# A change to a kernel

A Trainium2 kernel in raw Bass. Each change is traced through the code before it is run; then its result is given, and at the end why.

## The inputs

From the reference program:

~~~python
kernel_name = 'mk_decoder_preln_d2_seqx_r8_617a9c'
~~~

The reference program's inputs, by name, type and shape:

~~~text
x: float32 [8, 256, 128]
ctx_1024: float32 [8, 256, 128]
mask_SxS2_ik0: int32 [256, 256]
L0_attn_A_real: float32 [128]
L0_attn_A_imag: float32 [128]
L0_attn_B: float32 [128, 128]
L0_attn_C: float32 [128, 128]
L0_xattn_Wq: float32 [128, 128]
L0_xattn_bq: float32 [128]
L0_xattn_Wk: float32 [128, 128]
L0_xattn_bk: float32 [128]
L0_xattn_Wv: float32 [128, 128]
L0_xattn_bv: float32 [128]
L0_xattn_Wo: float32 [128, 128]
L0_xattn_bo: float32 [128]
L0_ffn_Wg: float32 [128, 128]
L0_ffn_bg: float32 [128]
L0_ffn_We: float32 [8, 128, 128]
L0_ffn_be: float32 [8, 128]
L1_attn_bv_q: float32 [128]
L1_attn_bv_k: float32 [128]
L1_attn_bv_v: float32 [128]
L1_xattn_Wq: float32 [128, 128]
L1_xattn_bq: float32 [128]
L1_xattn_Wk: float32 [128, 128]
L1_xattn_bk: float32 [128]
L1_xattn_Wv: float32 [128, 128]
L1_xattn_bv: float32 [128]
L1_xattn_Wo: float32 [128, 128]
L1_xattn_bo: float32 [128]
L1_ffn_Wg: float32 [8, 128]
L1_ffn_W1: float32 [8, 256, 128]
L1_ffn_W2: float32 [8, 128, 256]
L1_ffn_W3: float32 [8, 256, 128]
~~~

## The kernel

This version passes the check below. Parts that the changes do not touch are left out, as marked.

~~~python
from contextlib import ExitStack
import concourse.bass as bass
from concourse import mybir
ALU = mybir.AluOpType
ACT = mybir.ActivationFunctionType
AX = mybir.AxisListType
F32 = mybir.dt.float32
BF16 = mybir.dt.bfloat16
I32 = mybir.dt.int32
P = 128
B, S, D = 8, 256, 128
NT = B * S // P
H, HD = 16, 8
E = 8
# ... lines 15 to 60 left out
def decoder(nc, a, out):
    ctx = ExitStack()
    with ctx:
        def sb(name, shape, dt=F32):
            return ctx.enter_context(nc.sbuf_tensor(name, shape, dt))
        def sem(name):
            return ctx.enter_context(nc.semaphore(name))
# ... lines 68 to 71 left out
        score_ps = [bank(f"score_ps{i}") for i in range(2)]
        st_ps = [bank(f"st_ps{i}") for i in range(2)]
        pv_ps = bank("pv_ps")
        work_ps = [bank(f"work_ps{i}") for i in range(3)]
        lane_ps, o_ps, t_ps = work_ps[0:2], pv_ps, work_ps[2]
        quad_ps = [o_ps, t_ps]
        banks = score_ps + st_ps
        def turn_bank(i):
            return (lane_ps + score_ps)[i % 4]
        ident = sb("ident", [P, P])
# ... lines 82 to 106 left out
        wg_pad = sb("wg_pad", [P, 248])
# ... lines 108 to 116 left out
        x_all = sb("x_all", [P, NT, D])
        z6 = sb("z6", [P, NT, D])
# ... lines 119 to 131 left out
        ctx_in = ring("ctx_in", 2, [P, 2, D])
# ... lines 133 to 146 left out
        probs_all = sb("probs_all", [P, 24, S])
        probs = [probs_all[:, 2 * i:2 * i + 2, :] for i in range(12)]
        oT_all = sb("oT_all", [P, 8, S])
        onum, orec = sb("onum", [P, 2, H, 9]), sb("orec", [P, 2, H])
        att, attT = ring("att", 2, [P, 2, D]), ring("attT", 2, [P, S])
        lexp = ring("lexp", 2, [P, 2, D])
# ... lines 153 to 160 left out
        ytmp = ring("ytmp", 2, [P, 2, D])
        zv = ring("zv", 2, [P, 2, D])
# ... lines 163 to 167 left out
        stmp = probs_all[:, 2, :]
        wg_nat = probs_all[0:E, 3, 0:P]
        row_parts = probs_all[0:1, 9:12, :].rearrange("p a n -> p (a n)").bitcast(BF16)[:, 0:9 * P].rearrange(
            "p (s a n) -> p s a n", s=3, a=3)
        row_rest = probs_all[0:1, 13:15, :].rearrange("p a n -> p (a n)")[:, 0:3 * P].rearrange("p (a n) -> p a n", a=3)
        svrow, svs = probs_all[0:1, 4, 0:P], probs_all[0:1, 4, P:S]
        qk_perm = probs_all[0:1, 7:9, :].rearrange("p a (b n) -> p (a b) n", b=2)
        qk_rows = probs_all[0:1, 5:7, :].rearrange("p a (b n) -> p (a b) n", b=2)
        stk_f = stk_all[:, :, :].rearrange("p a n -> p (a n)").bitcast(F32)
        w1T, w3T, w2T = (stk_f[:, 2 * E * P * i:2 * E * P * (i + 1)].rearrange("p (a n) -> p a n", n=P) for i in range(3))
        zT6 = oT_all[:, :, :].rearrange("p a (b n) -> p (a b) n", n=P)
        xgT = z_all[:, :, :].rearrange("p a (b n) -> p (a b) n", n=P)
        xg = probs_all[:, 16:24, :].rearrange("p a (b n) -> p (a b) n", n=P)
# ... lines 181 to 189 left out
        probs_b = probs_all[:, :, :].rearrange("p a n -> p (a n)").bitcast(BF16)
# ... lines 191 to 195 left out
        idpair = sb("idpair", [16, 32 * E])
        idrows = sb("idrows", [16, E, 16], I32)
        ids = sb("ids", [P, 2 * E], I32)
        wslot = sb("wslot", [P, 2 * E])
# ... lines 200 to 207 stand in the diff
        kscr = [dram(f"kscr{i}", (SPLITS, P, S), BF16) for i in range(3)]
        qscr = [dram(f"qscr{i}", (SPLITS, P, S), BF16) for i in range(3)]
# ... lines 210 to 216 stand in the diff
        act_setup, setup_ps, setup_act = sem("act_setup"), sem("setup_ps"), sem("setup_act")
        small_ps, small_read = sem("small_ps"), sem("small_read")
        mask_ready, maskT_psum, mbias_ready = sem("mask_ready"), sem("maskT_psum"), sem("mbias_ready")
        dve_chain = sem("dve_chain")
# ... lines 221 to 250 left out
        rows_out = sem("rows_out")
        zT6_psum, zT6_ready = sem("zT6_psum"), sem("zT6_ready")
        pick_ready, pick_psum = sem("pick_ready"), sem("pick_psum")
        nm_ready, gate_exp = sem("nm_ready"), sem("gate_exp")
        cnt_ready, tot_psum = sem("cnt_ready"), sem("tot_psum")
        moe_turned, moe_wT = sem("moe_turned"), sem("moe_wT")
        hot_low_ready = sem("hot_low_ready")
# ... lines 258 to 269 stand in the diff
                eng.wait_ge(s, v)
        def head_at(h):
            return 64 * (h // 8), h % 8
        def quad_head(q, j):
# ... lines 274 to 287 left out
                ([nat[:, i, :] for i in range(0, 4)], wT[:, 0:4, :]),
                ([nat[:, i, :] for i in range(4, 8)], wT[:, 4:8, :])]
        turn_moe = []
        for src, dst in ((w1n, w1T), (w3n, w3T)):
# ... lines 292 to 298 stand in the diff
            return a[n].rearrange("(o n) -> o n", o=1)
        def col_of(n):
            return a[n].rearrange("(n o) -> n o", o=1)
        N_SMALL = 13
        @block.sync
        def _(sp):
# ... lines 305 to 326 left out
            def store_parts(src_parts, scr, plan, stored):
                slot = 0
                for run in plan:
                    n = len(run)
                    src = src_parts[:, run[0]:run[0] + 1, :].to_broadcast([P, n, S]) if run[0] == run[-1] else \
# ... lines 332 to 358 left out
            def hot_load(b):
                sp.wait_ge(hot_stored, 16 * (b + 1))
                wait(sp, zm_ready, 4 * b)
                sp.dma_start(hotw[:, :, :].rearrange("p e n -> p (e n)"),
                             hotscr[b % 2].rearrange("e n -> (e n)").rearrange("(o n) -> o n", o=1).to_broadcast([P, E * S])
# ... lines 364 to 369 left out
            for step in range(FIRST, END):
# ... lines 371 to 391 left out
                if step == AT["moe_load"]:
                    sp.wait_ge(y_psum[NSSM], B)
                    sp.wait_ge(y_psum[NFF], 2 * B)
# ... lines 395 to 402 stand in the diff
            sp.dma_start(out.rearrange("b (t p) d -> p (b t) d", p=P), x_all[:, :, :]).then_inc(rows_out, 16)
            sp.wait_ge(idrows_ready, 1)
            sp.dma_start(idscr.rearrange("e (h l) -> h e l", l=16), idrows[:, :, :]).then_inc(ids_stored, 16)
# ... lines 406 to 415 stand in the diff
            def step_(ins):
                n[0] += 1
                ins.then_inc(pool_step, 1)
                pool.wait_ge(pool_step, n[0])
            ts, tt = pool.tensor_scalar, pool.tensor_tensor
            step_(pool.memset(ident[:, :], 0.0))
            step_(pool.affine_select(out=ident[:, :], in_=ident[:, :], compare_op=ALU.not_equal, fill=1.0,
# ... lines 423 to 426 left out
            pool.memset(wg_pad[:, :], 0.0).then_inc(pool_const, 1)
            pool.tensor_copy(identb[:, :], ident[:, :])
# ... lines 429 to 454 left out
            def constants_moe():
# ... lines 456 to 466 left out
                step_(pool.tensor_copy(below[:, :].rearrange("p (c e) -> p c e", e=E),
                                       emask[:, :].unsqueeze(1).to_broadcast([P, NT, E])))
# ... lines 469 to 474 left out
            def norm(i, b):
                pool.wait_ge(ln_stats[i], b + 1)
                ts(shift[:, i, b, :], mean_of(i, b), -1.0, None, ALU.mult)
                step_(ts(var_eps[:, i, b, :], mv_all[:, i, b, :, 1], 1e-5, None, ALU.add))
# ... lines 479 to 508 left out
            def masked_part(b):
# ... lines 510 to 512 left out
                tt(em[b % 2][:, :, :, :], mvx[b % 2][:, :, :, :],
                   emx[b % 2][:, :, :].unsqueeze(3).to_broadcast([P, 2, H, 9]), ALU.mult).then_inc(em_ready, 1)
            def add_experts(b):
                pool.wait_ge(relu_done, b + 1)
                tt(xs(b), xs(b), ytmp[b % 2][:, :, :], ALU.add).then_inc(x_ready[NFF], 1)
            def sign_norm(b):
                pool.wait_ge(ln_stats[NSG], b + 1)
                step_(ts(var_eps[:, NSG, b, :], mv_all[:, NSG, b, :, 1], 1e-5, None, ALU.add))
# ... lines 521 to 528 left out
                tt(zv[b % 2][:, :, :], z_sg[b % 2][:, :, :], svb[:, :].unsqueeze(1).to_broadcast([P, 2, P]), ALU.mult)
            def sign_weights(b):
                pool.wait_ge(tanh_done, b + 1)
                step_(ts(aw[b % 2][:, :], aw[b % 2][:, :], 1.0, None, ALU.add))
                tt(aw[b % 2][:, :], aw[b % 2][:, :], halfmask[:, :], ALU.mult).then_inc(aw_ready, 1)
            for step in range(FIRST, END):
# ... lines 535 to 555 left out
                    sign_weights(b)
                for b in due(step, AT["moe_norm"], B):
                    norm(NMOE, b)
                if step == AT["constants"]:
# ... lines 560 to 595 stand in the diff
                return act.activation(o, i, ACT.Copy)
            for i, n in enumerate(("L0_xattn_bq", "L1_xattn_bq", "L0_xattn_bk", "L1_xattn_bk")):
                act.dma_start(qk_rows[:, i, :], row_of(n)).then_inc(ld_small, 16)
            act.dma_start(svrow, row_of("L1_attn_bv_v")).then_inc(ld_small, 16)
# ... lines 600 to 604 left out
            def turned(i):
# ... lines 606 to 611 left out
                copy(dst, src).then_inc(setup_act, 1)
# ... lines 613 to 616 left out
            copy(qk_perm.rearrange("p k (d h) -> p k h d", d=HD), qk_rows.rearrange("p k (h d) -> p k h d", d=HD))
            act.activation(svs, svrow, ACT.Sign).then_inc(act_setup, 1)
            turned(2)
            def norm_apply(i, b, o):
                act.wait_ge(ln_rstd[i], b + 1)
                for t in range(2):
                    ins = act.activation(o[:, t, :], xs(b)[:, t, :], ACT.Identity, bias=shift[:, i, b, t:t + 1],
                                         scale=inv_root[:, i, b, t:t + 1])
                ins.then_inc(z_ready[i], 1)
            def z_turned(i, b, o, ps):
                act.wait_ge(zT_psum[i], b + 1)
                copy(o, ps).then_inc(zT_ready[i], 1)
            def context_turned(b):
                act.wait_ge(ctxT_psum, b + 1)
                copy(ctxT[:, b, :], spot("ctx_turn")).then_inc(ctxT_ready, 1)
            def keys(k):
# ... lines 633 to 637 left out
                copy(columns_of(vx[k % 4], 0, HD),
                     spot("kv_mm")[:, S:2 * S].rearrange("p (t h d) -> p t h d", h=H, d=HD)).then_inc(v_ready, 1)
            def masked_values(b):
                act.wait_ge(mv_psum, b + 1)
                wait(act, em_ready, b - 1)
                copy(mvx[b % 2][:, :, :, :], spot("mv_mm")[:, 0:2 * H * 9]).then_inc(mv_ready, 1)
# ... lines 644 to 648 left out
            def maxima_turned(k):
# ... lines 650 to 652 left out
                copy(mT[k % 2][:, :], spot("max_turn")[0:48, :]).then_inc(m_copied, 1)
            def masked_exp(b):
                act.wait_ge(m_neg, b + 1)
                act.activation(emx[b % 2][:, :, :], emx[b % 2][:, :, :], ACT.Exp).then_inc(emx_ready, 1)
            def exps(n):
# ... lines 658 to 660 left out
                act.activation(probs[n % 12][:, :, :], st_ps[n % 2][:, :], ACT.Exp, scale=SCALE).then_inc(exp_done, 1)
            def evacuate(n):
                act.wait_ge(pv_done, 2 * n + 2)
                copy(oT_all[:, n % 8, :], pv_ps[:, 0:S]).then_inc(o_evac, 1)
            def attention_turned(k):
# ... lines 666 to 668 left out
                copy(attT[k % 2][:, :], spot("att_turn")).then_inc(attT_ready, 1)
            def logits(b):
                act.wait_ge(lg_psum, b + 1)
                wait(act, hot_ready, b - 1)
                copy(lexp[b % 2][:, :, :], spot("ff_logit")).then_inc(lg_copied, 1)
            def logit_exps(b):
                act.wait_ge(lg_max, b + 1)
                wait(act, lg_exp, b)
                for t in range(2):
                    ins = act.activation(ejunk[:, t, :], lexp[b % 2][:, t, :], ACT.Exp,
                                         bias=lmax[b % 2][:, 2 + t:3 + t], accum_out=lmax[b % 2][:, 4 + t:5 + t])
                ins.then_inc(lg_exp, 1)
            def hot_turned(b):
# ... lines 682 to 684 left out
                copy(hotT[b % 2][0:E, :], spot("ff_hturn")[0:E, :])
                copy(hotTb[b % 2][:, :], spot("ff_hturn")[0:E, :]).then_inc(hotT_ready, 1)
            def gated_experts(b):
# ... lines 688 to 690 left out
                for t in range(2):
                    ins = act.activation(ytmp[b % 2][:, t, :], spot("ff_expert")[:, P * t:P * t + P], ACT.Relu,
                                         scale=lmax[b % 2][:, 6 + t:7 + t])
                ins.then_inc(relu_done, 1)
            def signs(b):
# ... lines 696 to 698 left out
                act.activation(qb[b % 2][:, :], spot("sg_turn"), ACT.Sign, scale=sgn[:, 2:3]).then_inc(zT_ready[NSG], 1)
            def tanhs(b):
                act.wait_ge(sg_psum, b + 1)
                wait(act, y_psum[NSG], b - 1)
                act.activation(aw[b % 2][:, :], spot("sg_score")[:, 0:384], ACT.Tanh,
                               scale=2.0 / float(D) ** 0.5).then_inc(tanh_done, 1)
# ... lines 705 to 762 left out
            for j in range(4):
                act.wait_ge(zT6_psum, j + 1)
                copy(zT6[:, 4 * j:4 * j + 4, :], banks[j][:, :]).then_inc(zT6_ready, 1)
            act.wait_ge(nm_ready, 1)
            act.activation(ex[:, :], sc[:, :], ACT.Exp, bias=g[:, 2:3]).then_inc(gate_exp, 1)
            for i in range(len(turn_moe)):
                act.wait_ge(moe_turned, i + 1)
# ... lines 770 to 791 stand in the diff
            tr = nc.tensor.transpose
            pe.wait_ge(pool_const, 1)
            for i, ld, n in ((0, ld_ssm, 32), (1, ld_qk, 64), (2, ld_vo, 64)):
                pe.wait_ge(ld, n)
                for k, s in enumerate(turn[i][0]):
                    ins = tr(banks[i][:, P * k:P * k + P], s, ident[:, :])
                ins.then_inc(setup_ps, 1)
            for t in range(2):
                tr(pv_ps[:, P * t:P * t + P], ident[:, :], ident[:, :])
            pe.wait_ge(ld_small, 16 * N_SMALL)
            pe.wait_ge(act_setup, 1)
            tr(work_ps[2][:, S:S + E], wg_nat, ident[0:E, 0:E])
            for i in range(4):
                mm(work_ps[2][:, S + E + i:S + E + i + 1], qk_perm[:, i, :], ones[0:1, 0:1], start=True, stop=True)
            mm(work_ps[2][:, 384:512], ones[0:1, :], svs, start=True, stop=True)
            pe.wait_ge(setup_act, 3)
            for l in range(2):
                ins = mm(work_ps[2][0:1, P * l:P * l + P], cols[:, CV + l:CV + l + 1], wT[:, WO + l, :], start=True, stop=True)
# ... lines 810 to 817 left out
            def z_turn(i, b, z, item):
                pe.wait_ge(z_ready[i], b + 1)
                ps = take(item, zT_ready[i], b + 1)
                for t in range(2):
                    ins = tr(ps[:, P * t:P * t + P], z[:, t, :], ident[:, :])
                ins.then_inc(zT_psum[i], 1)
            def drive(b):
                pe.wait_ge(zT_ready[NSSM], b + 1)
                ps = take("ssm_drive", wa_ready, b + 1)
                mm(ps[:, :], wT[:, SB, :], zT_ssm[b % 2], start=True, stop=True).then_inc(w_psum, 1)
            def read_state(b):
                pe.wait_ge(h_ready, b + 1)
                ps = take("ssm_read", x_ready[NSSM], b + 1)
                for t in range(2):
                    y = ps[:, P * t:P * t + P]
                    for i in range(2):
                        ins = mm(y, ha[b % 2][:, i, P * t:P * t + P], wT[:, SC, :], start=(i == 0), stop=(i == 1))
                ins.then_inc(y_psum[NSSM], 1)
            def context_turn(b):
                pe.wait_ge(ctx_ld[b % 2], 16 * (b // 2 + 1))
                ps = take("ctx_turn", ctxT_ready, b + 1)
                for t in range(2):
                    ins = tr(ps[:, P * t:P * t + P], ctx_in[b % 2][:, t, :], ident[:, :])
                ins.then_inc(ctxT_psum, 1)
            def keys(k):
# ... lines 843 to 845 left out
                mm(ps[:, 0:S], wT[:, WK + l, :], ctxT[:, b, :], start=True, stop=True)
                for t in range(2):
                    ins = mm(ps[:, S + P * t:S + P * t + P], ctxT[:, b, P * t:P * t + P], wT[:, WV + l, :],
                             start=True, stop=True)
                ins.then_inc(kv_psum, 1)
            def masked_values(b):
# ... lines 852 to 854 left out
                for qt in range(2):
                    for kt in range(2):
                        ins = mm(ps[:, 144 * qt:144 * qt + 144].rearrange("p (h d) -> p h d", d=9),
# ... lines 858 to 860 left out
            def queries(k):
# ... lines 862 to 864 left out
                mm(ps[:, :], wT[:, WQ + l, :], zT_q[k % 2], start=True, stop=True).then_inc(q_psum, 1)
            def score_tile(n):
# ... lines 867 to 871 left out
                for i in range(2):
                    r0, t = head_at(2 * pair + i)
                    ins = mm(score_ps[n % 2][:, S * i:S * i + S], qst[k % 3][r0:r0 + MROW, t, P * qt:P * qt + P],
                             kst[k % 3][r0:r0 + MROW, t, :], start=True, stop=True)
                ins.then_inc(s_psum, 1)
            def max_turn(k):
                pe.wait_ge(m_split, k + 1)
                ps = take("max_turn", m_copied, k + 1)
                for t in range(2):
                    ins = mm(ps[0:48, P * t:P * t + P], mparts[k % 2][:, t, :], identb[:, :], start=True, stop=True)
                ins.then_inc(mT_psum, 1)
            def st_bias(n):
                wait(pe, exp_done, n - 1)
                mm(st_ps[n % 2][:, :], identb[:, :], mbias[:, n % 2, :].unsqueeze(1).to_broadcast([P, 2, S]),
                   start=True, stop=False)
            def st_tile(n):
# ... lines 888 to 894 left out
                for i in range(2):
                    r0, t = head_at(quad_head(s // 4, 2 * (s % 4 // 2) + i))
                    ins = mm(st_ps[n % 2][:, S * i:S * i + S], kst[k % 3][r0:r0 + KROWS, t, P * kt:P * kt + P],
                             qst[k % 3][r0:r0 + KROWS, t, :], start=not masked, stop=(not masked or i == 1))
                ins.then_inc(st_psum, 1)
            def values(n):
# ... lines 901 to 907 left out
                for kt in range(2):
                    for j in range(4):
                        h = quad_head(q, j)
                        ins = mm(pv_ps[32 * j:32 * j + 18, 0:S], vx[k % 4][:, kt, 18 * h - 9 * i:18 * h - 9 * i + 18],
# ... lines 912 to 914 left out
            def turn_out(k):
                pe.wait_ge(o_evac, 2 * k + 2)
                ps = take("out_turn", norm_done, k + 1)
                for t in range(2):
                    for o in range(2):
                        c = S * t + P * o
                        ins = tr(ps[:, c:c + P], oT_all[:, 2 * (k % 4) + o, P * t:P * t + P], ident[:, :])
                ins.then_inc(t_psum, 1)
            def turn_attention(k):
                pe.wait_ge(norm_done, k + 1)
                ps = take("att_turn", attT_ready, k + 1)
                for t in range(2):
                    ins = tr(ps[:, P * t:P * t + P], att[k % 2][:, t, :], ident[:, :])
                ins.then_inc(attT_psum, 1)
            def project(ps, lhs, w, brow):
                mm(ps[:, :], ones3[:, :], rows3[:, brow, :].unsqueeze(1).to_broadcast([P, 2, P]), start=True, stop=False)
                for t in range(2):
                    ins = mm(ps[:, P * t:P * t + P], lhs[:, P * t:P * t + P], w, start=False, stop=(t == 1))
# ... lines 933 to 941 left out
            def mask_turn():
                pe.wait_ge(mask_ready, 1)
                ps = take("mask", mbias_ready, 1)
                for kt in range(2):
                    for qt in range(2):
                        ins = tr(ps[:, S * kt + P * qt:S * kt + P * qt + P], mask[:, qt, P * kt:P * kt + P], ident[:, :])
# ... lines 948 to 954 left out
            def hot_turn(b):
                pe.wait_ge(hot_ready, b + 1)
                ps = take("ff_hturn", hotT_ready, b + 1)
                for t in range(2):
                    ins = tr(ps[0:E, P * t:P * t + P], hot[b % 2][:, t, :], ident[:, :])
                ins.then_inc(hotT_psum, 1)
            def experts(b, t):
                ps = take("ff_expert", relu_done, b + 1) if t == 0 else spot("ff_expert")
                y = ps[:, P * t:P * t + P]
                mm(y, hotT[b % 2][:, P * t:P * t + P], b_exp[:, :], start=True, stop=False)
                for e in range(E):
                    ins = mm(y, zm[:, e, P * t:P * t + P], w_exp[:, e, :], start=False, stop=(e == E - 1))
                ins.then_inc(y_psum[NFF], 1)
            def sign_scores(b):
                pe.wait_ge(zT_ready[NSG], b + 1)
                ps = take("sg_score", tanh_done, b + 1)
                mm(ps[:, 0:S], kb[b % 2][:, 0:P], qb[b % 2][:, :], start=True, stop=True)
                mm(ps[:, S:S + P], kb[b % 2][:, P:S], qb[b % 2][:, P:S], start=True, stop=True).then_inc(sg_psum, 1)
            def sign_out(b):
# ... lines 974 to 976 left out
                mm(ps[:, 0:P], w[:, 0:P], v[:, 0, :], start=True, stop=True)
                mm(ps[:, P:2 * P], w[:, P:S], v[:, 0, :], start=True, stop=False)
                mm(ps[:, P:2 * P], w[:, S:384], v[:, 1, :], start=False, stop=True).then_inc(y_psum[NSG], 1)
# ... lines 980 to 1036 left out
            for j in range(4):
                for k in range(4):
                    ins = tr(banks[j][:, P * k:P * k + P], z6[:, 4 * j + k, :], ident[:, :])
                ins.then_inc(zT6_psum, 1)
            for c in range(NT):
                if c % 4 == 0:
                    pe.wait_ge(zT6_ready, c // 4 + 1)
                ins = mm(o_ps[:, 0:P], wg_pad[:, 120 - E * c:248 - E * c], zT6[:, c, :], start=(c == 0), stop=(c == NT - 1))
            ins.then_inc(pick_psum, 1)
            pe.wait_ge(pick_ready, 1)
            tr(t_ps[0:1, 0:P], g[:, 0:1], ident[:, :]).then_inc(pick_psum, 1)
            pe.wait_ge(pick_ready, 2)
            mm(t_ps[:, 128:129], m8[0:1, P:2 * P], ones[0:1, 0:1], start=True, stop=True)
            mm(t_ps[:, 136:136 + E], ones[0:1, :], m8[0:1, P:P + E], start=True, stop=True).then_inc(pick_psum, 1)
            pe.wait_ge(ld_moe, 48)
            for step_ in range(1 + len(DIGITS)):
                n = 1 if step_ == 0 else 2 ** DIGITS[step_ - 1][1] - 1
                pe.wait_ge(cnt_ready, step_ + 1)
                mm(o_ps[:, 256:256 + n], blockb[:, :], cntb[:, 0:n], start=True, stop=True).then_inc(tot_psum, 1)
                if step_ < len(turn_moe):
                    if step_ >= 4:
                        pe.wait_ge(moe_wT, step_ - 3)
                    for k, src in enumerate(turn_moe[step_][0]):
                        ins = tr(turn_bank(step_)[:, P * k:P * k + P], src, ident[:, :])
                    ins.then_inc(moe_turned, 1)
            pe.wait_ge(pick_ready, 3)
            mm(t_ps[:, 144:145], blockf[:, :], g[:, 20:21], start=True, stop=True)
            mm(t_ps[:, 148:149], below[:, :], cum[:, P - 1:P], start=True, stop=True).then_inc(pick_psum, 1)
            pe.wait_ge(pick_ready, 4)
            mm(t_ps[:, 152:153], below[:, :], cum[:, P - 1:P], start=True, stop=True)
            mm(t_ps[:, 160:160 + E], ones[:, :], g[:, 24:24 + E], start=True, stop=True).then_inc(pick_psum, 1)
            pe.wait_ge(pick_ready, 5)
            tr(t_ps[:, 256:384], pos[:, :], ident[:, :]).then_inc(pick_psum, 1)
            pe.wait_ge(hot_tiles, 3)
            for e in range(E):
                for c in range(NT):
                    n = E * c + e
# ... lines 1074 to 1119 stand in the diff
            def link(ins):
                n[0] += 1
                ins.then_inc(dve_chain, 1)
                dve.wait_ge(dve_chain, n[0])
            ts, tt, stt = dve.tensor_scalar, dve.tensor_tensor, dve.scalar_tensor_tensor
# ... lines 1125 to 1138 left out
            link(ts(v[DR], cols[:, CAR:CAR + 1], -hdt, 1.0, ALU.mult, ALU.add))
            link(tt(v[T0], v[NI], v[NI], ALU.mult))
            link(stt(v[D2], v[DR], v[DR], v[T0], ALU.mult, ALU.add))
            link(dve.reciprocal(v[INV], v[D2]))
            link(ts(v[T1_], cols[:, CAR:CAR + 1], hdt, 1.0, ALU.mult, ALU.add))
            link(stt(v[T2_], v[T1_], v[DR], v[T0], ALU.mult, ALU.subtract))
            link(tt(v[AR], v[T2_], v[INV], ALU.mult))
            link(stt(v[AI], v[NI], 2.0, v[INV], ALU.mult, ALU.mult))
            rdt = DT ** 0.5
            link(stt(v[CR], v[DR], rdt, v[INV], ALU.mult, ALU.mult))
            link(stt(v[CI], v[NI], rdt, v[INV], ALU.mult, ALU.mult))
            link(tt(v[T0], v[AI], v[AI], ALU.mult))
            link(stt(v[T1_], v[AR], v[AR], v[T0], ALU.mult, ALU.add))
            link(ts(v[Z0], v[T1_], 0.0, None, ALU.is_equal))
            tt(v[M2], v[T1_], v[Z0], ALU.add).then_inc(tab_sq, 1)
# ... lines 1154 to 1158 left out
            link(ts(v[T0], v[T0], -0.5, 1.5, ALU.mult, ALU.add))
            link(tt(v[RS], v[RS], v[T0], ALU.mult))
            link(stt(v[UR], v[AR], v[RS], v[Z0], ALU.mult, ALU.add))
            link(tt(v[UI], v[AI], v[RS], ALU.mult))
            link(tt(v[T0], v[AI], v[UI], ALU.mult))
            link(stt(v[R], v[AR], v[UR], v[T0], ALU.mult, ALU.add))
# ... lines 1165 to 1168 left out
            while w < S:
                ts(stmp[:, 0:w], ei[:, 0:w], ui, None, ALU.mult)
                if 2 * w < S:
                    tt(v[T0], ui, ui, ALU.mult)
                    stt(ui2, ur, 2.0, ui, ALU.mult, ALU.mult)
                link(ts(stmp[:, P:P + w], er[:, 0:w], ui, None, ALU.mult))
                if 2 * w < S:
                    stt(ur2, ur, ur, v[T0], ALU.mult, ALU.subtract)
                stt(er[:, w:2 * w], er[:, 0:w], ur, stmp[:, 0:w], ALU.mult, ALU.subtract)
                link(stt(ei[:, w:2 * w], ei[:, 0:w], ur, stmp[:, P:P + w], ALU.mult, ALU.add))
# ... lines 1179 to 1182 left out
            link(stt(t1[:, :], er[:, :], v[CR], stmp, ALU.mult, ALU.subtract))
            link(stt(t2[:, :], esin[:, :], v[CR], t2[:, :], ALU.mult, ALU.add))
            def small_weights():
# ... lines 1186 to 1189 left out
                dve.tensor_copy(wg_pad[:, 120:128], ps[:, S:S + E])
                dve.tensor_copy(svb[:, :], ps[:, 384:512])
                ins = tt(rows[:, 0:2, :], rows[:, 0:2, :], ps[0:1, 0:2 * P].rearrange("p (a n) -> p a n", a=2), ALU.add)
# ... lines 1193 to 1201 left out
            def mask_bias():
                dve.wait_ge(maskT_psum, 1)
                turned = work_ps[2][:, :].rearrange("p (t q) -> p t q", t=2)
                ts(mbar[:, :, :], turned, -1.0, 1.0, ALU.mult, ALU.add)
                ts(mbias[:, :, :], turned, -1.0, -BIG, ALU.add, ALU.mult).then_inc(mbias_ready, 1)
# ... lines 1207 to 1211 left out
            def scan(b, i):
                dve.wait_ge(wa_ready, b + 1)
                ins = dve.tensor_tensor_scan(ga[b % 2][:, i, :], rdec[:, :], wa[b % 2][:, i, :], 0.0, ALU.mult, ALU.add)
                if i == 1:
                    ins.then_inc(scan_done, 1)
            def residual(i, b, ps):
                dve.wait_ge(y_psum[i], b + 1)
                tt(xs(b), xs(b), ps.rearrange("p (t d) -> p t d", t=2), ALU.add).then_inc(x_ready[i], 1)
# ... lines 1220 to 1222 left out
            def maximum(m):
# ... lines 1224 to 1228 left out
                s2 = score_ps[m % 2][:, :].rearrange("p (i k) -> p i k", i=2)
# ... lines 1230 to 1242 left out
            def normalise(k):
# ... lines 1244 to 1249 left out
                if k >= B:
                    dve.wait_ge(em_ready, k - B + 1)
                    link(tt(o4, t4, e4, ALU.add))
                    t4 = o4
                link(dve.reciprocal(r4, t4[:, :, :, HD]))
                tt(a4, t4[:, :, :, 0:HD], r4.unsqueeze(3).to_broadcast([P, 16, 2, HD]), ALU.mult).then_inc(norm_done, 1)
            def logit_max(b):
# ... lines 1257 to 1261 left out
                for t in range(2):
                    ins = stt(lge[:, t, :], lg[:, t, :], lm[:, t:t + 1], iota_rev[:, :], ALU.is_ge, ALU.mult)
# ... lines 1264 to 1276 left out
            def select(b, j):
# ... lines 1278 to 1280 left out
                tt(zm[:, 2 * j:2 * j + 2, :], zT_ff[b % 2].unsqueeze(1).to_broadcast([P, 2, S]),
# ... lines 1282 to 1338 left out
            ts(m8[0:1, P:2 * P].rearrange("p (c e) -> p c e", e=E), m8[0:1, 0:E].unsqueeze(1).to_broadcast([1, NT, E]),
               -1.0, None, ALU.mult).then_inc(pick_ready, 1)
            dve.wait_ge(pick_psum, 3)
            dve.tensor_copy(nm8[:, :], t_ps[:, 136:136 + E])
            dve.tensor_copy(g[:, 2:3], t_ps[:, 128:129]).then_inc(nm_ready, 1)
            room = float(CAP) - 0.5
            ts(eq[:, :], sc[:, :], 0.0, None, ALU.is_ge, ALU.add, accum_out=cntb[:, 0:1]).then_inc(cnt_ready, 1)
# ... lines 1346 to 1348 left out
            link(tt(F[:, 0:width], shifted[:, 0, 0:width], V.to_broadcast([P, width]), ALU.bitwise_xor))
            for k, (b, bits) in enumerate(DIGITS):
                width = 2 ** bits - 1
                for j in range(width):
                    ins = ts(cand[j], sc[:, :], F[:, j:j + 1].bitcast(F32), None, ALU.is_ge, ALU.add,
                             accum_out=cntb[:, j:j + 1])
                ins.then_inc(cnt_ready, 1)
                if k + 1 < len(DIGITS):
                    after = 2 ** DIGITS[k + 1][1] - 1
                    tt(NF[:, 0:after], shifted[:, k + 1, 0:after], V.to_broadcast([P, after]), ALU.bitwise_xor)
                dve.wait_ge(tot_psum, k + 2)
                link(ts(g[:, 44:44 + width], o_ps[:, 256:256 + width], room, None, ALU.is_ge, ALU.add, accum_out=g[:, 47:48]))
                link(ts(DB, g[:, 47:48], float(2 ** b), None, ALU.mult))
                if k + 1 < len(DIGITS):
                    tt(V, V, DB, ALU.bitwise_xor)
                    link(tt(F[:, 0:after], NF[:, 0:after], DB.to_broadcast([P, after]), ALU.bitwise_xor))
# ... lines 1365 to 1367 left out
            ts(sel[:, :], sc[:, :], thr, None, ALU.is_gt, ALU.add, accum_out=g[:, 20:21])
            link(ts(eq[:, :], sc[:, :], thr, None, ALU.is_equal))
            dve.tensor_tensor_scan(cum[:, :], ones[:, :], eq[:, :], 0.0, ALU.mult, ALU.add).then_inc(pick_ready, 1)
            dve.wait_ge(pick_psum, 4)
            ts(g[:, 4:5], t_ps[:, 144:145], -1.0, float(CAP), ALU.mult, ALU.add)
            link(dve.tensor_copy(g[:, 5:6], t_ps[:, 148:149]))
            link(ts(cum[:, :], cum[:, :], g[:, 5:6], g[:, 4:5], ALU.add, ALU.is_le))
            link(tt(eq[:, :], eq[:, :], cum[:, :], ALU.mult))
            link(tt(sel[:, :], sel[:, :], eq[:, :], ALU.add))
            dve.wait_ge(gate_exp, 1)
            dve.tensor_tensor_scan(cum[:, :], ones[:, :], sel[:, :], 0.0, ALU.mult, ALU.add)
            link(dve.tensor_tensor_reduce(eq[:, :], ex[:, :], sel[:, :], 1.0, 0.0, ALU.mult, ALU.add, g[:, 22:23]))
            ts(g[:, 24:24 + E], emask[:, :], g[:, 22:23], None, ALU.mult).then_inc(pick_ready, 1)
            dve.wait_ge(pick_psum, 5)
            dve.reciprocal(rs8[:, :], t_ps[:, 160:160 + E])
            link(dve.tensor_copy(g[:, 6:7], t_ps[:, 152:153]))
            link(stt(pos[:, :], cum[:, :], g[:, 6:7], sel[:, :], ALU.add, ALU.mult))
            ts(pos[:, :], pos[:, :], -1.0, None, ALU.add).then_inc(pick_ready, 1)
# ... lines 1386 to 1391 left out
            every = iota16[:, :].unsqueeze(1).to_broadcast([P, P, 16])
            tt(hot_low, low_f.unsqueeze(2).to_broadcast([P, P, 16]), every, ALU.is_equal).then_inc(hot_low_ready, 1)
            tt(hot_high, high_f.unsqueeze(2).to_broadcast([P, P, 16]), every, ALU.is_equal)
            dve.wait_ge(hot_low_ready, 1)
            tt(place[:, 1, E * TP:P, :].rearrange("p (c e) k -> p c (e k)", e=E),
               hot_low[:, E * TP:P, :].rearrange("p (c e) k -> p c (e k)", e=E),
               tilec[:, TP:NT].unsqueeze(2).to_broadcast([P, NT - TP, E * 16]), ALU.mult).then_inc(hot_tiles, 1)
            dve.wait_ge(id_psum, 1)
# ... lines 1400 to 1427 stand in the diff
        "L1_attn_bv_v", "L1_xattn_Wq", "L1_xattn_bq", "L1_xattn_Wk", "L1_xattn_bk", "L1_xattn_Wv", "L1_xattn_bv",
        "L1_xattn_Wo", "L1_xattn_bo", "L1_ffn_Wg", "L1_ffn_W1", "L1_ffn_W2", "L1_ffn_W3"]
def kernel(**inputs):
    import numpy as _np
# ... lines 1432 to 1440 left out
    out = nc.dram_tensor("out", (B, S, D), F32, kind="ExternalOutput").ap()
# ... lines 1442 to 1444 left out
~~~

## The check

Each version is built for the chip and then run in the instruction-level simulator with its race detector on. The run must end, and the outputs must be finite and agree with the reference within bounds. A version can fail by a data race, a semaphore race, a deadlock, NaN or inf, wrong values, a read of memory that it has not written, or a refusal by the build. The simulator fills memory that was never written with NaN and refuses most reads of bytes that still belong to an earlier tile.

## Change 1, to the kernel above

~~~diff
--- before.py
+++ after.py
@@ -200,8 +200,8 @@
         wlog = sb("wlog", [P, 2 * E])
         nm8 = sb("nm8", [P, E])
         rs8 = sb("rs8", [P, E])
-        act1 = [probs_all[:, 8 + 2 * i:10 + 2 * i, :] for i in range(2)]
-        hT = [probs_all[:, 12 + 2 * i:14 + 2 * i, :] for i in range(2)]
+        act1 = [probs_all[:, 8 + 2 * i, :].rearrange("p (t n) -> p t n", t=2) for i in range(2)]
+        hT = [probs_all[:, 12 + 2 * i, :].rearrange("p (t n) -> p t n", t=2) for i in range(2)]
         ysc = [zT_all[:, i, :].rearrange("p (i c) -> p i c", i=2) for i in range(2)]
         def dram(name, shape, dt):
             return nc.dram_tensor(name, shape, dt, kind="Internal").ap()
@@ -210,7 +210,6 @@
         hotscr = [dram(f"hotscr{i}", (E, S), BF16) for i in range(2)]
         idscr = dram("idscr", (E, CAP), I32)
         zrows = dram("zrows", (B * S, D), F32)
-        odd_sum = dram("odd_sum", (B * S, D), F32)
         ld_tab, ld_x0, ld_ssm, ld_qk, ld_vo = sem("ld_tab"), sem("ld_x0"), sem("ld_ssm"), sem("ld_qk"), sem("ld_vo")
         ld_small, ld_x, ld_ff, ld_moe = sem("ld_small"), sem("ld_x"), sem("ld_ff"), sem("ld_moe")
         pool_const, pool_step, pool_late = sem("pool_const"), sem("pool_step"), sem("pool_late")
@@ -258,12 +257,11 @@
         hot_tiles, id_psum, idrows_ready = sem("hot_tiles"), sem("id_psum"), sem("idrows_ready")
         ids_stored, ids_ready = sem("ids_stored"), sem("ids_ready")
         ws_added = sem("ws_added")
-        gathered = [sem(f"gathered{i}") for i in range(E)]
+        gathered = [sem(f"gathered{i}") for i in range(E + 1)]
         xgT_psum, xgT_ready, ws_psum, wslot_ready = sem("xgT_psum"), sem("xgT_ready"), sem("ws_psum"), sem("wslot_ready")
         up_psum, tanh1_done, hT_ready = sem("up_psum"), sem("tanh1_done"), sem("hT_ready")
         down_psum, y_ready = sem("down_psum"), sem("y_ready")
-        scattered = [sem(f"scattered{i}") for i in range(2)]
-        merged = sem("merged")
+        scattered = sem("scattered")
         block = ctx.enter_context(nc.Block())
         def wait(eng, s, v):
             if v > 0:
@@ -292,7 +290,8 @@
             turn_moe += [([src[:, i, :] for i in range(4 * j, 4 * j + 4)], dst[:, 4 * j:4 * j + 4, :]) for j in range(4)]
         turn_moe += [([w2n[:, 2 * j + i // 2, P * (i % 2):P * (i % 2) + P] for i in range(4)],
                       w2T[:, 4 * j:4 * j + 4, :]) for j in range(4)]
-        AHEAD_E = E
+        UNITS = 2 * E
+        AHEAD = 7
         TP = 9
         DIGITS = [(b, 2) for b in range(29, 0, -2)] + [(0, 1)]
         def row_of(n):
@@ -395,8 +394,6 @@
                     sp.wait_ge(kv_psum, SLOTS)
                     sp.dma_start(w1n[:, :, :], a["L1_ffn_W1"].rearrange("e (t p) c -> p (e t) c", p=P)).then_inc(ld_moe, 16)
                     sp.dma_start(w3n[:, :, :], a["L1_ffn_W3"].rearrange("e (t p) c -> p (e t) c", p=P)).then_inc(ld_moe, 16)
-                    sp.dma_start(odd_sum.rearrange("(p r) (h d) -> p (r h) d", p=P, h=2),
-                                 wg_pad[:, 0:64].unsqueeze(1).to_broadcast([P, 32, 64])).then_inc(rows_out, 16)
                     sp.dma_start(w2n[:, :, :], a["L1_ffn_W2"].rearrange("e c h -> c e h")).then_inc(ld_moe, 16)
             sp.wait_ge(z_ready[NMOE], B)
             sp.dma_start(zrows.rearrange("(t p) d -> p t d", p=P), z6[:, :, :]).then_inc(rows_out, 16)
@@ -406,10 +403,8 @@
             sp.wait_ge(ids_stored, 16)
             sp.dma_start(ids[:, :].rearrange("p (e i) -> p e i", i=2), idscr.rearrange("e (p i) -> p e i", i=2)
                          ).then_inc(ids_ready, 16)
-            sp.wait_ge(rows_out, 48)
-            sp.wait_ge(scattered[0], 16 * E)
-            sp.wait_ge(scattered[1], 16 * E)
-            sp.wait_ge(merged, 16)
+            sp.wait_ge(rows_out, 32)
+            sp.wait_ge(scattered, 16 * UNITS)
         @block.gpsimd
         def _(pool):
             n = [0]
@@ -560,36 +555,31 @@
                     constants()
                 if step == AT["constants_moe"]:
                     constants_moe()
-            def gather(e):
-                for k in (2 * e, 2 * e + 1):
-                    pool.indirect_dma_start(out=xg[:, k, :], out_offset=None, in_=zrows[:, :],
-                                            in_offset=bass.IndirectOffsetOnAxis(ap=ids[:, k:k + 1], axis=0)
-                                            ).then_inc(gathered[e], 16)
-            def scatter(e):
-                pool.wait_ge(y_ready, e + 1)
-                wait(pool, scattered[e % 2], 32 * (e // 2))
-                for i in range(2):
-                    k = 2 * e + i
-                    pool.indirect_dma_start(out=(out.rearrange("b s d -> (b s) d"), odd_sum)[e % 2],
-                                            out_offset=bass.IndirectOffsetOnAxis(ap=ids[:, k:k + 1], axis=0),
-                                            in_=ysc[e % 2][:, i, :], in_offset=None, compute_op=ALU.add,
-                                            ).then_inc(scattered[e % 2], 16)
+            def gather(u):
+                pool.indirect_dma_start(out=xg[:, u, :], out_offset=None, in_=zrows[:, :],
+                                        in_offset=bass.IndirectOffsetOnAxis(ap=ids[:, u:u + 1], axis=0)
+                                        ).then_inc(gathered[u if u < 2 else u // 2 + 1], 16)
+            def scatter(u):
+                pool.wait_ge(y_ready, u + 1)
+                wait(pool, scattered, 32 * (u // 2))
+                pool.indirect_dma_start(out=out.rearrange("b s d -> (b s) d"),
+                                        out_offset=bass.IndirectOffsetOnAxis(ap=ids[:, u:u + 1], axis=0),
+                                        in_=ysc[u // 2 % 2][:, u % 2, :], in_offset=None, compute_op=ALU.add,
+                                        ).then_inc(scattered, 16)
             pool.wait_ge(hot_low_ready, 1)
             tt(place[:, 1, 0:E * TP, :].rearrange("p (c e) k -> p c (e k)", e=E),
                hot_low[:, 0:E * TP, :].rearrange("p (c e) k -> p c (e k)", e=E),
                tilec[:, 0:TP].unsqueeze(2).to_broadcast([P, TP, E * 16]), ALU.mult).then_inc(hot_tiles, 1)
-            pool.wait_ge(rows_out, 48)
+            pool.wait_ge(rows_out, 32)
             pool.wait_ge(ids_ready, 16)
-            for e in range(AHEAD_E):
-                gather(e)
+            for u in range(AHEAD):
+                gather(u)
             for e in range(E):
-                scatter(e)
-                if e + AHEAD_E < E:
-                    gather(e + AHEAD_E)
-            pool.wait_ge(scattered[0], 16 * E)
-            pool.wait_ge(scattered[1], 16 * E)
-            pool.dma_start(out.rearrange("b (r s) d -> (b r) (s d)", r=16), odd_sum.rearrange("(a s) d -> a (s d)", a=128),
-                           accum_op=ALU.add, max_dma_last_dim=8192).then_inc(merged, 16)
+                scatter(2 * e)
+                scatter(2 * e + 1)
+                for u in (AHEAD + 2 * e, AHEAD + 2 * e + 1):
+                    if u < UNITS:
+                        gather(u)
         @block.scalar
         def _(act):
             def copy(o, i):
@@ -770,22 +760,21 @@
                 copy(turn_moe[i][1], turn_bank(i)[:, :].rearrange("p (k n) -> p k n", n=P)).then_inc(moe_wT, 1)
             act.wait_ge(hot_low_ready, 1)
             act.activation(place[:, 0, :, :], hot_low, ACT.Copy, scale=tokp[:, 0:1]).then_inc(hot_tiles, 1)
-            def turned_in(e):
-                act.wait_ge(xgT_psum, e + 1)
-                copy(xgT[:, 2 * e:2 * e + 2, :], lane_ps[e % 2][:, 0:S]).then_inc(xgT_ready, 1)
-            def gated(e):
-                act.wait_ge(up_psum, e + 1)
-                if e >= 2:
-                    act.wait_ge(hT_ready, e - 1)
-                act.activation(act1[e % 2], score_ps[e % 2][:, :], ACT.Tanh, scale=0.5).then_inc(tanh1_done, 1)
-                act.wait_ge(ws_added, e + 1)
-                act.activation(wslot[:, 2 * e:2 * e + 2], wlog[:, 2 * e:2 * e + 2], ACT.Exp).then_inc(wslot_ready, 1)
+            def turned_in(u):
+                act.wait_ge(xgT_psum, u + 1)
+                copy(xgT[:, u, :], lane_ps[u % 2][:, 0:P]).then_inc(xgT_ready, 1)
+            def gated(u):
+                act.wait_ge(up_psum, u + 1)
+                if u >= 2:
+                    act.wait_ge(hT_ready, u - 1)
+                act.activation(act1[u % 2], score_ps[u % 2][:, 0:S], ACT.Tanh, scale=0.5).then_inc(tanh1_done, 1)
+                act.wait_ge(ws_added, u + 1)
+                act.activation(wslot[:, u:u + 1], wlog[:, u:u + 1], ACT.Exp).then_inc(wslot_ready, 1)
             turned_in(0)
-            turned_in(1)
-            for e in range(E):
-                gated(e)
-                if e + 2 < E:
-                    turned_in(e + 2)
+            for u in range(UNITS):
+                if u + 1 < UNITS:
+                    turned_in(u + 1)
+                gated(u)
         @block.tensor
         def _(pe):
             mm = nc.tensor.matmul
@@ -1074,46 +1063,42 @@
                     ins = mm(st_ps[0][0:16, 32 * e:32 * e + 32].rearrange("p (v k) -> p v k", v=2), hot_high[:, n, :],
                              place[:, :, n, :], start=(c == 0), stop=(c == NT - 1))
             ins.then_inc(id_psum, 1)
-            def down(e):
-                pe.wait_ge(hT_ready, e + 1)
-                if e >= 2:
-                    pe.wait_ge(y_ready, e - 1)
-                for i in range(2):
-                    for t in range(2):
-                        ins = mm(quad_ps[e % 2][:, P * i:P * i + P], hT[e % 2][:, t, P * i:P * i + P],
-                                 w2T[:, 2 * e + t, :], start=(t == 0), stop=(t == 1))
+            def down(u):
+                pe.wait_ge(hT_ready, u + 1)
+                if u >= 2:
+                    pe.wait_ge(y_ready, u - 1)
+                for t in range(2):
+                    ins = mm(quad_ps[u % 2][:, 0:P], hT[u % 2][:, t, :], w2T[:, 2 * (u // 2) + t, :],
+                             start=(t == 0), stop=(t == 1))
                 ins.then_inc(down_psum, 1)
             pe.wait_ge(moe_wT, len(turn_moe))
-            def turn_in(e):
-                pe.wait_ge(gathered[e], 32)
-                if e >= 2:
-                    pe.wait_ge(ws_added, e - 1)
-                for i in range(2):
-                    ins = tr(lane_ps[e % 2][:, P * i:P * i + P], xg[:, 2 * e + i, :], ident[:, :])
-                ins.then_inc(xgT_psum, 1)
-            def score_again(e):
-                pe.wait_ge(xgT_ready, e + 1)
-                for i in range(2):
-                    ins = mm(lane_ps[e % 2][:, S + i:S + i + 1], xgT[:, 2 * e + i, :], wg_pad[:, 120 + e:121 + e],
-                             start=True, stop=True)
-                ins.then_inc(ws_psum, 1)
+            def turn_in(u):
+                if u < 2:
+                    pe.wait_ge(gathered[u], 16)
+                else:
+                    pe.wait_ge(gathered[u // 2 + 1], 32)
+                if u >= 2:
+                    pe.wait_ge(ws_added, u - 1)
+                tr(lane_ps[u % 2][:, 0:P], xg[:, u, :], ident[:, :]).then_inc(xgT_psum, 1)
+            def up(u):
+                e = u // 2
+                pe.wait_ge(xgT_ready, u + 1)
+                mm(lane_ps[u % 2][:, S:S + 1], xgT[:, u, :], wg_pad[:, 120 + e:121 + e],
+                   start=True, stop=True).then_inc(ws_psum, 1)
+                if u >= 2:
+                    pe.wait_ge(hT_ready, u - 1)
+                for t in range(2):
+                    mm(score_ps[u % 2][:, P * t:P * t + P], w1T[:, 2 * e + t, :], xgT[:, u, :], start=True, stop=True)
+                    ins = mm(st_ps[u % 2][:, P * t:P * t + P], w3T[:, 2 * e + t, :], xgT[:, u, :], start=True, stop=True)
+                ins.then_inc(up_psum, 1)
             turn_in(0)
-            turn_in(1)
-            for e in range(E):
-                score_again(e)
-                if e >= 2:
-                    pe.wait_ge(hT_ready, e - 1)
-                for t in range(2):
-                    mm(score_ps[e % 2][:, S * t:S * t + S], w1T[:, 2 * e + t, :], xgT[:, 2 * e:2 * e + 2, :],
-                       start=True, stop=True)
-                    ins = mm(st_ps[e % 2][:, S * t:S * t + S], w3T[:, 2 * e + t, :], xgT[:, 2 * e:2 * e + 2, :],
-                             start=True, stop=True)
-                ins.then_inc(up_psum, 1)
-                if e >= 1:
-                    down(e - 1)
-                if e + 2 < E:
-                    turn_in(e + 2)
-            down(E - 1)
+            for u in range(UNITS):
+                up(u)
+                if u + 1 < UNITS:
+                    turn_in(u + 1)
+                if u >= 1:
+                    down(u - 1)
+            down(UNITS - 1)
         @block.vector
         def _(dve):
             n = [0]
@@ -1400,28 +1385,28 @@
             link(dve.tensor_copy(idpair[:, :], st_ps[0][0:16, 0:32 * E]))
             pair = idpair[:, :].rearrange("p (e v k) -> p e v k", v=2, k=16)
             stt(idrows[:, :, :], pair[:, :, 1, :], float(P), pair[:, :, 0, :], ALU.mult, ALU.add).then_inc(idrows_ready, 1)
-            def weigh(e):
-                dve.wait_ge(down_psum, e + 1)
-                dve.wait_ge(wslot_ready, e + 1)
+            def weigh(u):
+                e = u // 2
+                dve.wait_ge(down_psum, u + 1)
+                dve.wait_ge(wslot_ready, u + 1)
                 if e >= 2:
-                    dve.wait_ge(scattered[e % 2], 32 * (e // 2))
-                for i in range(2):
-                    ins = ts(ysc[e % 2][:, i, :], quad_ps[e % 2][:, P * i:P * i + P],
-                             wslot[:, 2 * e + i:2 * e + i + 1], rs8[:, e:e + 1], ALU.mult, ALU.mult)
-                ins.then_inc(y_ready, 1)
-            for e in range(E):
-                dve.wait_ge(ws_psum, e + 1)
-                ts(wlog[:, 2 * e:2 * e + 2], lane_ps[e % 2][:, S:S + 2], nm8[:, e:e + 1], None, ALU.add).then_inc(ws_added, 1)
-                dve.wait_ge(tanh1_done, e + 1)
-                if e >= 2:
-                    dve.wait_ge(down_psum, e - 1)
-                link(stt(act1[e % 2], act1[e % 2], 1.0, score_ps[e % 2][:, :].rearrange("p (t c) -> p t c", t=2),
+                    dve.wait_ge(scattered, 32 * (e - 1))
+                ts(ysc[e % 2][:, u % 2, :], quad_ps[u % 2][:, 0:P], wslot[:, u:u + 1], rs8[:, e:e + 1],
+                   ALU.mult, ALU.mult).then_inc(y_ready, 1)
+            for u in range(UNITS):
+                dve.wait_ge(ws_psum, u + 1)
+                ts(wlog[:, u:u + 1], lane_ps[u % 2][:, S:S + 1], nm8[:, u // 2:u // 2 + 1], None,
+                   ALU.add).then_inc(ws_added, 1)
+                dve.wait_ge(tanh1_done, u + 1)
+                if u >= 2:
+                    dve.wait_ge(down_psum, u - 1)
+                link(stt(act1[u % 2], act1[u % 2], 1.0, score_ps[u % 2][:, 0:S].rearrange("p (t c) -> p t c", t=2),
                          ALU.add, ALU.mult))
-                stt(hT[e % 2], act1[e % 2], 0.5, st_ps[e % 2][:, :].rearrange("p (t c) -> p t c", t=2),
+                stt(hT[u % 2], act1[u % 2], 0.5, st_ps[u % 2][:, 0:S].rearrange("p (t c) -> p t c", t=2),
                     ALU.mult, ALU.mult).then_inc(hT_ready, 1)
-                if e >= 1:
-                    weigh(e - 1)
-            weigh(E - 1)
+                if u >= 1:
+                    weigh(u - 1)
+            weigh(UNITS - 1)
 _INS = ["x", "ctx_1024", "mask_SxS2_ik0", "L0_attn_A_real", "L0_attn_A_imag", "L0_attn_B", "L0_attn_C",
         "L0_xattn_Wq", "L0_xattn_bq", "L0_xattn_Wk", "L0_xattn_bk", "L0_xattn_Wv", "L0_xattn_bv", "L0_xattn_Wo",
         "L0_xattn_bo", "L0_ffn_Wg", "L0_ffn_bg", "L0_ffn_We", "L0_ffn_be", "L1_attn_bv_q", "L1_attn_bv_k",
~~~

### Trace

**Step 1. The diff, hunk by hunk.**
- `act1`, `hT`: each shrinks from two rows of `probs_all` to one (rows 8, 10 and 12, 14), viewed as [P, 2, 128].
- `odd_sum` and its zero-fill DMA go. `rows_out` drops from 48 to 32.
- `gathered` has E+1 = 9 semaphores, `scattered` becomes one, and `merged` goes.
- `UNITS = 16`, `AHEAD = 7` replace `AHEAD_E`.
- Pool: gather and scatter run per unit, all scatters go to `out`, and the merge DMA goes.
- ACT: `turned_in`, `gated` per unit, with `turned_in(u + 1)` before `gated(u)`.
- PE: `turn_in`, `up`, `down` per unit on `lane_ps`, `score_ps`, `st_ps`, `quad_ps`.
- DVE: `weigh` and the gating loop per unit, with `scattered` waits of `32 * (e - 1)`.

**Step 2. Aliases and shapes.** The new `act1` and `hT` rows lie inside the old ranges 8..11 and 12..15, so no new bytes are claimed. `probs_all[:, 8, :]` is [P, 256], which splits into 2 × 128. ACT reads `score_ps[u % 2][:, 0:S]`, 256 columns, for 256 outputs. `xg` and `xgT` each have 8 × 2 = 16 slots of 128, so unit u has a slot of its own and none is reused. `down` takes `hT[u % 2][:, t, :]` (128 hidden × 128 tokens) against `w2T[:, 2 * (u // 2) + t, :]`, giving tokens × D. The column `ids[:, u:u + 1]` equals the old k = 2e + i, and `wg_pad[:, 120 + e:121 + e]`, `nm8` and `rs8` use u // 2. The index mapping agrees.

**Step 3. `rows_out` and `ld_moe`.** The printed increments are the `zrows` store and the `out` store: 16 + 16 = 32. Pool waits 32 before any gather or scatter, so both have landed. The removed third store explains the former 48. `ld_moe` still gets three weight loads, 48, as PE expects.

**Step 4. Do the gathers count right?** u = 0 and 1 use `gathered[0]` and `gathered[1]` at 16. u = 2, 3 use index 2, and u = 14, 15 use index 8, inside 9. `turn_in(2)` waits 32, needing gathers 2 and 3; both full increments are required, so no partial completion can satisfy it.

Could `AHEAD = 7` starve PE? Gathers 0..6 go first. Pool then issues 7, 8 after scatters 0, 1; 9, 10 after 2, 3; 11, 12 after 4, 5; 13, 14 after 6, 7; and 15 after 8, 9. `turn_in(6)` needs gather 7, hence `y_ready` 2. PE reaches it in trip 5, after `down(3)` was issued in trip 4, so `weigh(1)` needs nothing from behind it. `turn_in(14)` needs gather 15, hence scatter 9 and `y_ready` 10; PE is in trip 13 with `down(11)` issued. The gathers cannot close a cycle.

**Step 5. Cross-engine order, first trips.** PE: `turn_in(0)`, `up(0)` on `xgT_ready` 1, `turn_in(1)`. ACT: `turned_in(0)`, `turned_in(1)` on `xgT_psum` 2, which PE supplies without needing `gated(0)`. ACT then runs `gated(0)` with `up_psum` 1 and `ws_added` 1. DVE adds the logit after `ws_psum` 1, gates after `tanh1_done` 1 and raises `hT_ready` to 1.

Trip 1: PE `up(1)`, `turn_in(2)` on `ws_added` 1, `down(0)` on `hT_ready` 1. ACT `turned_in(2)`, then `gated(1)`. DVE gates unit 1, then `weigh(0)` on `down_psum` 1 and `wslot_ready` 1.

**Step 6. A middle trip, u = 7.** ACT stands in `turned_in(8)` with `gated(6)` issued. PE needs `up(7)`: `xgT_ready` 8 and `hT_ready` 6 (unit 5), then `turn_in(8)`: `ws_added` 7 (unit 6) and gathers 8, 9. DVE's add for unit 6 follows gating of unit 5 and `weigh(4)`, which need `tanh1_done` 6 and `down_psum` 5, both supplied earlier. Gather 9 follows scatter 3, `y_ready` 4. `down(6)` then needs `hT_ready` 7, obtainable from the issued `gated(6)`, and `y_ready` 5, from `weigh(4)`. No edge points forward.

Last: `up(15)`, `down(14)`, `down(15)`. DVE finishes unit 15, then `weigh(14)` and `weigh(15)`. Every count that PE, ACT and DVE hand each other in this loop ends at 16.

**Step 7. PSUM reuse.** `lane_ps[u % 2]`: `turn_in(u)` waits `ws_added` u − 1, which covers DVE's read for unit u − 2; ACT's read of that unit was covered by `xgT_ready` in `up(u - 2)`. The logit matmul shares the bank with ACT's copy, but `xgT_ready` u + 1 precedes it. `score_ps` and `st_ps`: `hT_ready` u − 1 follows both DVE reads, and DVE had already waited for the tanh. `quad_ps`: `down(u)` waits `y_ready` u − 1, which is `weigh(u - 2)`. In one bank, the t = 1 matmul with `start=True` clears written-bits, but the t = 0 product is already complete and is only read. For first uses, `moe_wT` covers the turn banks, and the `st_ps[0]` read into `idpair` precedes `idrows_ready`, the id store and load, the gathers and PE's wait.

**Step 8. SBUF reuse.** `act1[u % 2]`: ACT waits `hT_ready` u − 1 before rewriting. `hT[u % 2]`: DVE waits `down_psum` u − 1. DVE's in-place update of `act1` is wrapped in `link` before it is read again, which meets the Trainium skill's VectorE warning that same-engine read-after-write needs a semaphore. `wslot` and `wlog` columns are written once each.

**Step 9. Is one `scattered` semaphore ambiguous?** Scatters 2e and 2e + 1 wait 32e, the sum of all earlier scatters. No scatter of expert e is issued before that sum is complete, so its partial +1 writes cannot stand in for an older one. `weigh` for e = 2 waits 32, exactly scatters 0..3? The count gives 32 = two scatters, units 0 and 1, which is expert 0, the last user of `ysc[0]`; that is what is needed. For e = 7 the wait is 192 = 12 scatters, through expert 5, the last user of `ysc[1]`. Expert 6's scatters need 192 before issue, so the threshold is unambiguous.

**Step 10. Accumulation into `out`.** The Trainium skill's DMA page warns that an accumulate reads and later writes, so overlapping ones lose additions. Experts share tokens, and `wait(pool, scattered, 32 * (u // 2))` fully separates experts. The two scatters of one expert can overlap, but its slots come from the running count of `sel`, so their tokens differ; the earlier version had the same pair in flight on one tensor. The base `out` rows landed under `rows_out` 32. The removed merge is no longer needed, since every expert adds to `out` directly. SP ends on 16 × 16 = 256, all scatters.

**Step 11. Weighing.** No fault appears. The riskiest new access is the accumulate of consecutive experts into one `out`, closed by the wait of `32 * (u // 2)`. Next is the shorter gather lead, closed by the counts of step 4. Aliases in unprinted lines remain unverified, though the new footprints are subsets of the old. The forecast is that the version passes.

Verdict before the run: it passes the check (chance of passing: 90 in 100).

### Result

The version passed the check. It also gave the right result on a Trainium2 chip.

## Why change 1 passed

A near version failed with a semaphore race:

~~~text
SemaphoreRace: PE (I-6818) waits for semaphore $234 gathered0 >= 16, which can be met by Pool (I-1523) (incremented it to 16) and also by Pool (I-1526) (incremented it to 32): on hardware the wait may pass after either.
~~~

From that version to this one:

~~~diff
--- before.py
+++ after.py
@@ -258,5 +258,5 @@
         ids_stored, ids_ready = sem("ids_stored"), sem("ids_ready")
         ws_added = sem("ws_added")
-        gathered = [sem(f"gathered{i}") for i in range(E)]
+        gathered = [sem(f"gathered{i}") for i in range(E + 1)]
         xgT_psum, xgT_ready, ws_psum, wslot_ready = sem("xgT_psum"), sem("xgT_ready"), sem("ws_psum"), sem("wslot_ready")
         up_psum, tanh1_done, hT_ready = sem("up_psum"), sem("tanh1_done"), sem("hT_ready")
@@ -559,5 +559,5 @@
                 pool.indirect_dma_start(out=xg[:, u, :], out_offset=None, in_=zrows[:, :],
                                         in_offset=bass.IndirectOffsetOnAxis(ap=ids[:, u:u + 1], axis=0)
-                                        ).then_inc(gathered[u // 2], 16)
+                                        ).then_inc(gathered[u if u < 2 else u // 2 + 1], 16)
             def scatter(u):
                 pool.wait_ge(y_ready, u + 1)
@@ -1074,5 +1074,8 @@
             pe.wait_ge(moe_wT, len(turn_moe))
             def turn_in(u):
-                pe.wait_ge(gathered[u // 2], 16 if u == 0 else 32)
+                if u < 2:
+                    pe.wait_ge(gathered[u], 16)
+                else:
+                    pe.wait_ge(gathered[u // 2 + 1], 32)
                 if u >= 2:
                     pe.wait_ge(ws_added, u - 1)
~~~

The easiest place to break was the counting of gathers 0 and 1. `turn_in(0)` now runs before unit 1 is needed, while Pool issues `gather(0)` and `gather(1)` back to back with nothing between them.

In the near version both incremented `gathered[u // 2]`, index 0, and PE waited for 16 at u = 0. The message names this: `gathered0 >= 16` can be met by Pool I-1523 (to 16) or counted with I-1526 (to 32). The DMA skill page gives the chip's reason: each SDMA engine adds 1 on its own, so two DMAs in flight on one semaphore can reach 16 together before the first has landed. `tr` would then read unfinished rows of `xg[:, 0, :]`.

The passing line `gathered[u if u < 2 else u // 2 + 1]` gives units 0 and 1 a semaphore each, waited on at 16. Later pairs share one of indices 2 to 8, but PE waits for 32, the pair's whole total, so no smaller count can pass. In the original, both gathers of an expert also shared a semaphore, protected by `pe.wait_ge(gathered[e], 32)`.

The shared `scattered` keeps the same rule: `wait(pool, scattered, 32 * (u // 2))` holds the next expert's scatters until all earlier ones are complete. The version also gave the right result on the chip.

The trace in hindsight. The forecast was right. Step 4 decided it: units 0 and 1 on `gathered[0]` and `gathered[1]` at 16, later pairs at 32, indices up to 8 of 9. It did not spell out that one shared semaphore with a wait at 16 would be the race. Step 9 applied that reasoning to `scattered`, and its 192 for expert 7 recounts to 12 scatters. Step 10 rested partly on left-out lines for the claim that tokens of one expert's two scatters differ. The runs support the absence of a gather deadlock and the single-tensor accumulation for the tested input. Step 7 gave no line for the first use of `quad_ps`; `pe.wait_ge(hT_ready, u + 1)` orders it after the earlier DVE reads.

To carry over. When work is split so that a consumer waits for the first of two DMAs formerly awaited as a pair, check that each separately awaited DMA has its own semaphore, or that the increments its wait does not count are ordered after that wait or after the increments it counts. A shared one is sound here only where the wait is for the total of everything that can be issued on it before that count is reached.
